# A change to a kernel

A Trainium2 kernel in Tile for eight cores. Each change is traced through the code before it is run; then its result is given, and at the end why.

## The reference

~~~python
import numpy as np
import jax
import jax.numpy as jnp
def _softmax(x, axis=-1):
    return jax.nn.softmax(x, axis=axis)
def _gelu(x):
    return jax.nn.gelu(x, approximate=True)
def _silu(x):
    return jax.nn.silu(x)
def _sigmoid(x):
    return jax.nn.sigmoid(x)
def _layernorm(x, axis=-1, eps=1e-05):
    m = jnp.mean(x, axis=axis, keepdims=True)
    v = jnp.var(x, axis=axis, keepdims=True)
    return (x - m) / jnp.sqrt(v + eps)
def _scatter_add(tgt, idx, src, axis=0):
    return tgt.at[idx].add(src)
def _segment_sum(src, seg, n):
    return jax.ops.segment_sum(src, seg, n)
kernel_name = 'mk_prb_d1_jaxref_r8_bd8a87'
def setup_float32(seed: int=0):
    np.random.seed(seed)
    _w = jnp.asarray
    def _L0_attn_setup():
        import jax, jax.numpy as jnp
        import numpy as np
        N_EMBD = 128
        BLOCK_SIZE = 256
        B = 8
        LN_EPS = 1e-05
        def _mlp(x, W1, b1, W2, b2):
            h = jax.nn.gelu(x @ W1 + b1, approximate=False)
            return h @ W2 + b2
        key = jax.random.key(0)
        ks = jax.random.split(key, 14)
        C = N_EMBD
        std = 0.02
        d = {'x': jax.random.normal(ks[0], (B, BLOCK_SIZE, C), dtype=jnp.float32)}
        names = ['q', 'k', 'v']
        i = 1
        for n in names:
            d[f'W1{n}'] = jax.random.normal(ks[i], (C, C), dtype=jnp.float32) * std
            i += 1
            d[f'b1{n}'] = jnp.zeros((C,), dtype=jnp.float32)
            d[f'W2{n}'] = jax.random.normal(ks[i], (C, C), dtype=jnp.float32) * std
            i += 1
            d[f'b2{n}'] = jnp.zeros((C,), dtype=jnp.float32)
        d['ln_w'] = jnp.ones((C,), dtype=jnp.float32)
        d['ln_b'] = jnp.zeros((C,), dtype=jnp.float32)
        return d
    _L0_attn_in = _L0_attn_setup()
    def _L0_ffn_setup():
        import jax, jax.numpy as jnp
        import numpy as np
        D = 128
        E = 12
        HS = 2 * D
        HR = 3 * D
        TAU = 1.5
        def _geglu(h):
            a, g = jnp.split(h, 2, axis=-1)
            return a * jax.nn.gelu(g, approximate=False)
        key = jax.random.key(0)
        ks = jax.random.split(key, 12)
        def xavier(k, shape):
            fan_in, fan_out = (shape[-2], shape[-1])
            lim = jnp.sqrt(6.0 / (fan_in + fan_out))
            return jax.random.uniform(k, shape, jnp.float32, -lim, lim)
        x = jax.random.normal(ks[0], (2, 128, D), jnp.float32)
        Ws1 = xavier(ks[1], (D, 2 * HS))
        bs1 = jnp.zeros((2 * HS,), jnp.float32)
        Ws2 = xavier(ks[2], (HS, D))
        bs2 = jnp.zeros((D,), jnp.float32)
        We1 = xavier(ks[3], (E, D, 2 * HR))
        be1 = jnp.zeros((E, 2 * HR), jnp.float32)
        We2 = xavier(ks[4], (E, HR, D))
        be2 = jnp.zeros((E, D), jnp.float32)
        Wr = xavier(ks[5], (D, E))
        br = jnp.zeros((E,), jnp.float32)
        return {'x': x, 'Ws1': Ws1, 'bs1': bs1, 'Ws2': Ws2, 'bs2': bs2, 'We1': We1, 'be1': be1, 'We2': We2, 'be2': be2, 'Wr': Wr, 'br': br}
    _L0_ffn_in = _L0_ffn_setup()
    _d = {'L0_attn_x': _L0_attn_in['x'], 'L0_attn_W1q': _L0_attn_in['W1q'], 'L0_attn_b1q': _L0_attn_in['b1q'], 'L0_attn_W2q': _L0_attn_in['W2q'], 'L0_attn_b2q': _L0_attn_in['b2q'], 'L0_attn_W1k': _L0_attn_in['W1k'], 'L0_attn_b1k': _L0_attn_in['b1k'], 'L0_attn_W2k': _L0_attn_in['W2k'], 'L0_attn_b2k': _L0_attn_in['b2k'], 'L0_attn_W1v': _L0_attn_in['W1v'], 'L0_attn_b1v': _L0_attn_in['b1v'], 'L0_attn_W2v': _L0_attn_in['W2v'], 'L0_attn_b2v': _L0_attn_in['b2v'], 'L0_attn_ln_w': _L0_attn_in['ln_w'], 'L0_attn_ln_b': _L0_attn_in['ln_b'], 'L0_ffn_Ws1': _L0_ffn_in['Ws1'], 'L0_ffn_bs1': _L0_ffn_in['bs1'], 'L0_ffn_Ws2': _L0_ffn_in['Ws2'], 'L0_ffn_bs2': _L0_ffn_in['bs2'], 'L0_ffn_We1': _L0_ffn_in['We1'], 'L0_ffn_be1': _L0_ffn_in['be1'], 'L0_ffn_We2': _L0_ffn_in['We2'], 'L0_ffn_be2': _L0_ffn_in['be2'], 'L0_ffn_Wr': _L0_ffn_in['Wr'], 'L0_ffn_br': _L0_ffn_in['br']}
    _x0 = _d['L0_attn_x']
    _d['L0_attn_x'] = jax.random.normal(jax.random.fold_in(jax.random.key(0), 1), (8, 512, 128), dtype=_x0.dtype)
    del _x0
    return _d
def reference_float32(L0_attn_x, L0_attn_W1q, L0_attn_b1q, L0_attn_W2q, L0_attn_b2q, L0_attn_W1k, L0_attn_b1k, L0_attn_W2k, L0_attn_b2k, L0_attn_W1v, L0_attn_b1v, L0_attn_W2v, L0_attn_b2v, L0_attn_ln_w, L0_attn_ln_b, L0_ffn_Ws1, L0_ffn_bs1, L0_ffn_Ws2, L0_ffn_bs2, L0_ffn_We1, L0_ffn_be1, L0_ffn_We2, L0_ffn_be2, L0_ffn_Wr, L0_ffn_br):
    def _L0_attn_ref(x, W1q, b1q, W2q, b2q, W1k, b1k, W2k, b2k, W1v, b1v, W2v, b2v, ln_w, ln_b):
        import jax, jax.numpy as jnp
        import numpy as np
        N_EMBD = 128
        BLOCK_SIZE = 256
        B = 8
        LN_EPS = 1e-05
        def _mlp(x, W1, b1, W2, b2):
            h = jax.nn.gelu(x @ W1 + b1, approximate=False)
            return h @ W2 + b2
        Bsz, T, C = x.shape
        q = _mlp(x, W1q, b1q, W2q, b2q)
        k = _mlp(x, W1k, b1k, W2k, b2k)
        v = _mlp(x, W1v, b1v, W2v, b2v)
        scale = np.sqrt(N_EMBD * BLOCK_SIZE).astype(np.float32)
        scores = jnp.einsum('bid,bjd->bij', q, k) / scale
        mask = jnp.tril(jnp.ones((T, T), dtype=scores.dtype))
        scores = scores * mask
        out = jnp.einsum('bij,bjd->bid', scores, v)
        mu = jnp.mean(out, axis=-1, keepdims=True)
        var = jnp.mean(jnp.square(out - mu), axis=-1, keepdims=True)
        out = (out - mu) * jax.lax.rsqrt(var + LN_EPS) * ln_w + ln_b
        return out
    def _L0_ffn_ref(x, Ws1, bs1, Ws2, bs2, We1, be1, We2, be2, Wr, br):
        import jax, jax.numpy as jnp
        import numpy as np
        D = 128
        E = 12
        HS = 2 * D
        HR = 3 * D
        TAU = 1.5
        def _geglu(h):
            a, g = jnp.split(h, 2, axis=-1)
            return a * jax.nn.gelu(g, approximate=False)
        B, T, Dm = x.shape
        xf = x.reshape(-1, Dm)
        ys = _geglu(xf @ Ws1 + bs1) @ Ws2 + bs2
        logits = (xf @ Wr + br) / TAU
        top_val, top_idx = jax.lax.top_k(logits, 2)
        top_w = jax.nn.softmax(top_val, axis=-1)
        onehot = jax.nn.one_hot(top_idx, E, dtype=x.dtype)
        w = jnp.einsum('nke,nk->ne', onehot, top_w)
        h = jnp.einsum('nd,edh->enh', xf, We1) + be1[:, None, :]
        act = _geglu(h)
        yE = jnp.einsum('enh,ehd->end', act, We2) + be2[:, None, :]
        yr = jnp.einsum('end,ne->nd', yE, w)
        return (ys + yr).reshape(B, T, Dm)
    x = L0_attn_x
    xn = _layernorm(x, axis=-1)
    x = x + _L0_attn_ref(xn, L0_attn_W1q, L0_attn_b1q, L0_attn_W2q, L0_attn_b2q, L0_attn_W1k, L0_attn_b1k, L0_attn_W2k, L0_attn_b2k, L0_attn_W1v, L0_attn_b1v, L0_attn_W2v, L0_attn_b2v, L0_attn_ln_w, L0_attn_ln_b) + _L0_ffn_ref(xn, L0_ffn_Ws1, L0_ffn_bs1, L0_ffn_Ws2, L0_ffn_bs2, L0_ffn_We1, L0_ffn_be1, L0_ffn_We2, L0_ffn_be2, L0_ffn_Wr, L0_ffn_br)
    return x
_drawn_inputs = setup_float32
def setup_float32(seed=0):
    import zlib
    import numpy as np
    out = dict(_drawn_inputs(seed))
    spreads = {'L0_attn_b1q': (0.0, 0.1),
     'L0_attn_b2q': (0.0, 0.1),
     'L0_attn_b1k': (0.0, 0.1),
     'L0_attn_b2k': (0.0, 0.1),
     'L0_attn_b1v': (0.0, 0.1),
     'L0_attn_b2v': (0.0, 0.1),
     'L0_attn_ln_w': (1.0, 0.2),
     'L0_attn_ln_b': (0.0, 0.1),
     'L0_ffn_bs1': (0.0, 0.1),
     'L0_ffn_bs2': (0.0, 0.1),
     'L0_ffn_be1': (0.0, 0.272),
     'L0_ffn_be2': (0.0, 0.1),
     'L0_ffn_br': (0.0, 0.1)}
    factors = {'L0_attn_W1v': 2.769}
    for name, (base, spread) in spreads.items():
        noise = np.random.default_rng([zlib.crc32(name.encode()), seed]).standard_normal(out[name].shape)
        drawn = base * np.exp(spread * noise) if base else spread * noise
        out[name] = jnp.asarray(drawn.astype(out[name].dtype))
    for name, factor in factors.items():
        out[name] = (out[name] * factor).astype(out[name].dtype)
    return out
def setup_inputs():
    return {k: jnp.asarray(v).astype(jnp.bfloat16) for k, v in setup_float32(0).items()}
def reference(**inputs):
    out = reference_float32(**{k: v.astype(jnp.float32) for k, v in inputs.items()})
    return jax.tree.map(lambda v: v.astype(jnp.bfloat16), out)
~~~

## The kernel

This version passes the check below. Parts that the changes do not touch are left out, as marked.

~~~python
import numpy as np
import concourse.bass as bass
import concourse.replica_groups as rg
from concourse import mybir
from concourse.ap import dram_disjoint_views
from concourse.libnrt import PhysicalAddress
BF = mybir.dt.bfloat16
F32 = mybir.dt.float32
AF = mybir.ActivationFunctionType
OP = mybir.AluOpType
ET = mybir.EngineType
E = 12
C = 128
TAU = 1.5
SCALE = float(1.0 / np.sqrt(np.float32(128 * 256)))
WIN = ((0, 64), (0, 96), (32, 128), (64, 128))
REACH = ((0, 1), (0, 1, 2), (1, 2, 3), (2, 3))
X = 32
def input_shard_spec():
    return {"L0_attn_x": (("core_a", "core_b", "hbm"), None, None)}
def _rank_phys(arm, r):
    return rg.logical_to_physical_core_id(arm.logical - arm.logical % 8 + r, arm.node_id_4)
def kernel(tc, ins, outs):
    nc = tc.nc
    out = outs[0]
    A = {k[len("L0_attn_"):]: v for k, v in ins.items() if k.startswith("L0_attn_")}
    Fn = {k[len("L0_ffn_"):]: v for k, v in ins.items() if k.startswith("L0_ffn_")}
    v, s, g, t_, sy = nc.vector, nc.scalar, nc.gpsimd, nc.tensor, nc.sync
# ... lines 29 to 33 left out
    ):
        def pt(name, tag=None, shape=(128, 512), dt=F32):
            return pp.tile(list(shape), dt, name=name, tag="bank", bufs=6)
        ordered = tc.manual_schedule(engines={ET.PE, ET.Activation, ET.DVE, ET.Pool, ET.SP})
        ordered.__enter__()
        x = cp.tile([128, 4, 128], BF, name="x")
        sy.dma_start(out=x[:].rearrange("p (u j) d -> p u j d", j=2), in_=A["x"][0].rearrange("(u p j) d -> p u j d", p=128, j=2))
        be1 = cp.tile([128, 768], BF, name="be1")
        rows = cp.tile([128, 128], BF, name="rows")
        brows = cp.tile([128, 128], BF, name="brows")
        onesb = cp.tile([128, 128], BF, name="onesb")
        mhalf = cp.tile([128, 4], F32, name="mhalf")
        nones = cp.tile([128, 128], BF, name="nones")
        P = wp.tile([128, 4, 6, 128, 2], BF, name="P")
# ... lines 48 to 57 left out
        Px = wp.tile([128, 2, 128], BF, name="Px")
        ax = wp.tile([128, 3, 128], BF, name="ax")
        offs = cp.tile([128, 5, E], BF, name="offs")
        thr = cp.tile([128, 9], F32, name="thr")
        BD = cp.tile([128, 4, 128], BF, name="BD")
        wcat = cp.tile([128, 4, 32], BF, name="wcat")
        v.memset(wcat[:], 0.0)
        v.memset(wcat[:, 0, E:E + 2], 1.0)
        zero = onesb[:].unsqueeze(1)
        s.activation(out=be1[:].rearrange("p (a b) -> p a b", b=128), in_=zero.to_broadcast([128, 6, 128]), func=AF.Copy, scale=0.0)
        s.activation(out=BD[:], in_=zero.to_broadcast([128, 4, 128]), func=AF.Copy, scale=0.0)
        s.activation(out=ax[:], in_=zero.to_broadcast([128, 3, 128]), func=AF.Copy, scale=0.0)
        R = {n: k for k, n in enumerate(("b1v", "b1q", "b1k", "b2q", "b2k", "bs1"))}
        B = {"b2v": 0}
        def load_row(eng, n, src):
            k = src[:].shape[0] // 128
            tile, r = (rows, R[n]) if n in R else (brows, B[n])
            eng.dma_start(out=tile[r:r + k, :], in_=src[:].rearrange("(r p) -> r p", p=128))
        Wr = cp.tile([128, E], BF, name="Wr")
        br = cp.tile([128, E], BF, name="br")
        W = {n: cp.tile([128, 128], BF, name=n) for n in ("W1q", "W1k", "W1v", "W2q", "W2k", "W2v")}
        sy.dma_start(out=Wr[:], in_=Fn["Wr"][:, :])
        sy.dma_start(out=br[:], in_=Fn["br"][:].partition_broadcast(128))
# ... lines 81 to 88 left out
        sy.dma_start(out=be1[0:E, :], in_=Fn["be1"][:, :])
        Ws1 = cp.tile([128, 2, 2, 128], BF, name="Ws1")
        sy.dma_start(out=Ws1[:], in_=Fn["Ws1"][:, :].rearrange("d (k j p) -> d k j p", k=2, j=2))
        W1 = cp.tile([128, E, 2, 128, 3], BF, name="W1")
        W2 = cp.tile([128, E, 3, 128], BF, name="W2")
        Ws2 = cp.tile([128, 2, 128], BF, name="Ws2")
        lnw = cp.tile([128, 128], BF, name="lnw")
        def load_w1(a, b):
            sy.dma_start(out=W1[:, a:b], in_=Fn["We1"][a:b].rearrange("e d (k p j) -> d e k p j", k=2, j=3))
        def load_w2(a, b):
            sy.dma_start(out=W2[:, a:b], in_=Fn["We2"][a:b].rearrange("e (p j) d -> p e j d", j=3))
        load_w1(0, 2)
        load_w2(0, 2)
        sy.dma_start(out=Ws2[:], in_=Fn["Ws2"][:, :].rearrange("(j p) d -> p j d", j=2))
        sy.dma_start(out=lnw[:], in_=A["ln_w"][:].partition_broadcast(128))
# ... lines 104 to 110 left out
        for t in range(4):
            sy.dma_start(out=BD[32 * t:32 * t + E, t, :], in_=Fn["be2"][:, :])
        for k, src in enumerate((Fn["bs2"], A["ln_b"])):
            sy.dma_start(out=BD[E + k:E + k + 1, :, :], in_=src[:].rearrange("(o k d) -> o k d", o=1, k=1).to_broadcast([1, 4, 128]))
        W1x = cp.tile([128, 2, 128, 3], BF, name="W1x")
        W2x = cp.tile([128, 3, 128], BF, name="W2x")
        idx = wp.tile([128, 8], mybir.dt.uint32, name="idx")
        warm = cp.tile([128, 4], F32, name="warm")
        s.activation(out=warm[:], in_=mhalf[:], func=AF.Gelu)
        ident = cp.tile([128, 128], BF, name="ident")
        g.affine_select(out=ident[:], in_=onesb[:], pattern=[[-1, 128]], compare_op=OP.is_equal, fill=0.0, base=0, channel_multiplier=1)
        mle = cp.tile([128, 128], BF, name="mle")
        g.affine_select(out=mle[:], in_=onesb[:], pattern=[[1, 128]], compare_op=OP.is_ge, fill=0.0, base=0, channel_multiplier=-1)
        iotaT = cp.tile([128, 512], BF, name="iotaT")
# ... lines 125 to 127 left out
        own = cp.tile([128, 128], BF, name="own")
        v.scalar_tensor_tensor(out=own[:], in0=ident[:], scalar=129.0, in1=mle[:], op0=OP.mult, op1=OP.subtract)
        cen = cp.tile([128, 128], BF, name="cen")
        v.scalar_tensor_tensor(out=cen[:], in0=onesb[:], scalar=-1.0 / 128, in1=ident[:], op0=OP.mult, op1=OP.add)
        dummy = pt("dummy")
        def spin(n):
            for _ in range(n):
                t_.matmul(dummy[:], lhsT=onesb[:], rhs=nones[:].unsqueeze(1).to_broadcast([128, 4, 128]), start=True, stop=True)
# ... lines 136 to 138 left out
        whl = wp.tile([128, 2, E], BF, name="whl")
        s.copy(out=whl[:, 0, :], in_=smp[:, 0:E])
# ... lines 141 to 143 left out
        xT = wp.tile([128, 512], BF, name="xT")
        s.copy(out=xT[:], in_=xTp[:].rearrange("p t c -> p (t c)"))
        acc = [pp.tile([128, 2, 128], F32, name="acc%d" % u, tag="acc", bufs=2) for u in range(2)]
# ... lines 147 to 149 left out
        st1 = wp.tile([128, 4, 6], F32, name="st1")
        mv1 = wp.tile([128, 4, 2], F32, name="mv1")
        ve1 = wp.tile([128, 4], F32, name="ve1")
        rstd1 = wp.tile([128, 4], F32, name="rstd1")
        bve = wp.tile([128, 4, E], F32, name="bve")
        def stats_of(u):
            for t in (2 * u, 2 * u + 1):
                v.bn_stats(out=st1[:, t, :], in_=x[:, t, :])
            for t in (2 * u, 2 * u + 1):
                v.bn_aggr(out=mv1[:, t, :], in_=st1[:, t, :])
            hs = slice(2 * u, 2 * u + 2)
            v.tensor_scalar(out=ve1[:, hs], in0=mv1[:, hs, 1], scalar1=1e-5, scalar2=None, op0=OP.add)
            g.tensor_tensor(out=rstd1[:, hs], in0=ve1[:, hs], in1=mhalf[:, hs], op=OP.pow)
        def bve_of(u):
            hs = slice(2 * u, 2 * u + 2)
            v.tensor_tensor(out=bve[:, hs], in0=ve1[:, hs].unsqueeze(2).to_broadcast([128, 2, E]), in1=br[:].unsqueeze(1).to_broadcast([128, 2, E]), op=OP.mult)
# ... lines 166 to 174 left out
        cat = cp.tile([128, 4, E, 2], BF, name="cat")
        g.iota(cat[:, :, :, 0:1], pattern=[[128, 4], [0, E], [0, 1]], base=-256, channel_multiplier=1, allow_small_or_imprecise_dtypes=True)
        pcol = cp.tile([128, 1], F32, name="pcol")
# ... lines 178 to 184 left out
        cmpv = cp.tile([128, 2, 128, 2], BF, name="cmpv")
        def selr(n):
            return ident[:, B[n]:B[n] + 1].to_broadcast([128, 128])
        nmr1 = wp.tile([128, 4], F32, name="nmr1")
        brs = wp.tile([128, 4, E], F32, name="brs")
        z = wp.tile([128, 4, E], F32, name="z")
        m8 = wp.tile([128, 4, 8], F32, name="m8")
        top = wp.tile([128, 4, 2, E], BF, name="top")
        rk = wp.tile([128, 4, E], BF, name="rk")
        dn = wp.tile([128, 2, E], F32, name="dn")
        xn = wp.tile([128, 4, 128], BF, name="xn")
        xnT = wp.tile([128, 512], BF, name="xnT")
        xnTp = [pt("xnTp%d" % u, shape=(128, 2, 128), dt=BF) for u in range(2)]
        M = top[:, :, 1, :]
        def brs_of(u):
            hs = slice(2 * u, 2 * u + 2)
            v.tensor_tensor(out=brs[:, hs], in0=bve[:, hs], in1=rstd1[:, hs].unsqueeze(2).to_broadcast([128, 2, E]), op=OP.mult)
        def nmr_of(u):
            hs = slice(2 * u, 2 * u + 2)
            v.scalar_tensor_tensor(out=nmr1[:, hs], in0=mv1[:, hs, 0], scalar=-1.0, in1=rstd1[:, hs], op0=OP.mult, op1=OP.mult)
        def z_of(u):
            hs = slice(2 * u, 2 * u + 2)
            v.tensor_tensor(out=z[:, hs], in0=lgp[u][:], in1=brs[:, hs], op=OP.add)
        def max_of(u):
            for t in (2 * u, 2 * u + 1):
                v.max(out=m8[:, t, :], in_=z[:, t, :])
        def top_of(u):
            hs = slice(2 * u, 2 * u + 2)
            v.tensor_tensor(out=top[:, hs], in0=z[:, hs].unsqueeze(2).to_broadcast([128, 2, 2, E]), in1=m8[:, hs, 0:2].unsqueeze(3).to_broadcast([128, 2, 2, E]), op=OP.is_ge)
        def xn_of(t):
            s.activation(out=xn[:, t, :], in_=x[:, t, :], func=AF.Identity, bias=nmr1[:, t:t + 1], scale=rstd1[:, t:t + 1])
        def xn_transpose(t):
            t_.transpose(xnTp[t // 2][:, t % 2, :], xn[:, t, :], ident[:])
        def xnT_evac(u):
            s.copy(out=xnT[:, 256 * u:256 * u + 256], in_=xnTp[u][:].rearrange("p t c -> p (t c)"))
        def build_p(t):
            a, b = WIN[t]
            v.tensor_tensor(
                out=P[:, t, :, a:b, :],
                in0=rk[:, t, :].rearrange("p (g e) -> p g e", e=2).unsqueeze(2).to_broadcast([128, 6, b - a, 2]),
                in1=cmpv[:, t // 2, a:b, :].unsqueeze(1).to_broadcast([128, 6, b - a, 2]),
                op=OP.is_equal,
            )
# ... lines 228 to 268 left out
        s.copy(out=dn[:], in_=dnp[:])
# ... lines 270 to 274 left out
        dz = wp.tile([128, 4], F32, name="dz")
        g.tensor_tensor(out=dz[:], in0=m8[:, :, 0], in1=m8[:, :, 1], op=OP.subtract)
        dr = wp.tile([128, 4], F32, name="dr")
        g.tensor_tensor(out=dr[:], in0=dz[:], in1=rstd1[:], op=OP.mult)
        th = wp.tile([128, 4], F32, name="th")
# ... lines 280 to 282 left out
        bcol = wp.tile([128, 16], F32, name="bcol")
        s.copy(out=bcol[:], in_=btp[:])
        bep = pt("bep", shape=(128, 6, E), dt=BF)
# ... lines 286 to 289 left out
        becol = wp.tile([128, 6, E], F32, name="becol")
        bqs = wp.tile([128, 1], F32, name="bqs")
        g.tensor_scalar(out=bqs[:], in0=bcol[:, R["b2q"]:R["b2q"] + 1], scalar1=SCALE, scalar2=None, op0=OP.mult)
        w2 = wp.tile([128, 4], F32, name="w2")
        g.tensor_scalar(out=w2[:], in0=th[:], scalar1=-0.5, scalar2=0.5, op0=OP.mult, op1=OP.add)
        e1t = wp.tile([128, 4, E], F32, name="e1t")
        g.tensor_tensor(out=e1t[:], in0=top[:, :, 0, :], in1=th[:].unsqueeze(2).to_broadcast([128, 4, E]), op=OP.mult)
        mw = wp.tile([128, 4, E], F32, name="mw")
# ... lines 298 to 300 left out
        msk = cp.tile([128, 2, 2, 128], BF, name="msk")
# ... lines 302 to 304 left out
        def bc(n, k=0):
            return bcol[:, R[n] + k:R[n] + k + 1]
        hps, hT = {}, {}
        def hid(n):
            hps[n] = pt("h" + n)
            t_.matmul(hps[n][:], lhsT=W["W1" + n][:], rhs=xnT[:], start=True, stop=True)
        def hid_gelu(n):
            hT[n] = wp.tile([128, 512], BF, name="hT" + n)
            s.activation(out=hT[n][:], in_=hps[n][:], func=AF.Gelu, bias=bc("b1" + n))
        xg = wp.tile([128, E, C], BF, name="xg")
        xgp = {}
        def gather(ch, ts):
            if ch not in xgp:
                xgp[ch] = pt("xgp%d" % ch, shape=(128, 6, 32, 2))
            need = REACH[ch]
            for t in ts:
                t_.matmul(xgp[ch][:], lhsT=xn[:, t, :], rhs=P[:, t, :, 32 * ch:32 * ch + 32, :], start=t == need[0], stop=t == need[-1])
        def copy(eng, o, i):
            (eng.copy if eng is s else eng.tensor_copy)(out=o, in_=i)
        def gather_evac(ch, eng):
            copy(eng, xg[:, :, 32 * ch:32 * ch + 32].rearrange("p (g e) c -> p g c e", e=2), xgp[ch][:])
        wTb = {}
        wT = wp.tile([128, 128], BF, name="wT")
        def w_transpose():
            wTb[0] = pt("wTp", shape=(128, 128), dt=BF)
            t_.transpose(wTb[0][:], wcat[:].rearrange("p t e -> p (t e)"), ident[:])
        def w_evac(eng):
            copy(eng, wT[:], wTb[0][:])
        def acc_bias():
            for u in range(2):
                t_.matmul(acc[u][:], lhsT=wT[:], rhs=BD[:, 2 * u:2 * u + 2, :], start=False, stop=False)
        qT = wp.tile([128, 512], BF, name="qT")
        kT = wp.tile([128, 512], BF, name="kT")
        vv = wp.tile([128, 4, 128], BF, name="vv")
        qkv = {}
        def v_mm():
            vps = qkv["v"] = pt("vps")
            t_.matmul(vps[:], lhsT=selr("b2v"), rhs=brows[:].unsqueeze(1).to_broadcast([128, 4, 128]), start=True, stop=False)
            for t in range(4):
                t_.matmul(vps[:, t * 128:(t + 1) * 128], lhsT=hT["v"][:, t * 128:(t + 1) * 128], rhs=W["W2v"][:], start=False, stop=t == 3)
        def v_evac(eng):
            copy(eng, vv[:].rearrange("p t d -> p (t d)"), qkv["v"][:])
        def qk_mm(n):
            qkv[n] = pt(n + "ps")
            t_.matmul(qkv[n][:], lhsT=W["W2" + n][:], rhs=hT[n][:], start=True, stop=True)
        def q_evac(eng):
            if eng is s:
                s.activation(out=qT[:], in_=qkv["q"][:], func=AF.Identity, bias=bqs[:], scale=SCALE)
            else:
                v.tensor_scalar(out=qT[:], in0=qkv["q"][:], scalar1=SCALE, scalar2=bqs[:], op0=OP.mult, op1=OP.add)
        def k_evac(eng):
            if eng is s:
                s.activation(out=kT[:], in_=qkv["k"][:], func=AF.Identity, bias=bc("b2k"))
            else:
                v.tensor_scalar(out=kT[:], in0=qkv["k"][:], scalar1=bc("b2k"), scalar2=None, op0=OP.add)
        tkb = {}
        def slots(es):
            if not tkb:
                tkb[0] = pt("tkp", shape=(128, E, 2))
            tkp = tkb[0]
            for e in es:
                for t in range(4):
                    t_.matmul(tkp[:, e, :], lhsT=P[:, t, e // 2, :, e % 2], rhs=cat[:, t, e, :], start=t == 0, stop=t == 3)
        tk = wp.tile([128, E, 2], F32, name="tk")
        hg, ha, gg, ac, y, PT = {}, {}, {}, {}, {}, {}
        def Hg(e):
            hg[e] = pt("hg", shape=(128, 3, C))
            for j in range(3):
                t_.matmul(hg[e][:, j, :], lhsT=W1[:, e, 1, :, j], rhs=xg[:, e, :], start=True, stop=True)
        def Ha(e):
            ha[e] = pt("ha", shape=(128, 4, C))
            for j in range(3):
                t_.matmul(ha[e][:, j, :], lhsT=W1[:, e, 0, :, j], rhs=xg[:, e, :], start=True, stop=True)
        def G(e, j):
            if e not in gg:
                gg[e] = rp.tile([128, 3, C], BF, name="gg", bufs=4)
            s.activation(out=gg[e][:, j, :], in_=hg[e][:, j, :], func=AF.Gelu, bias=becol[:, 3 + j, e:e + 1])
        def Mu(e, j):
            if e not in ac:
                ac[e] = rp.tile([128, 3, C], BF, name="ac", bufs=4)
            v.scalar_tensor_tensor(out=ac[e][:, j, :], in0=ha[e][:, j, :], scalar=becol[:, j, e:e + 1], in1=gg[e][:, j, :], op0=OP.add, op1=OP.mult)
        def Y(e):
            yp = ha[e][:, 3, :]
            for j in range(3):
                t_.matmul(yp, lhsT=ac[e][:, j, :], rhs=W2[:, e, j, :], start=j == 0, stop=j == 2)
        def weigh(eng, o, i, w):
            if eng is s:
                s.activation(out=o, in_=i, func=AF.Copy, scale=w)
            else:
                v.tensor_scalar(out=o, in0=i, scalar1=w, scalar2=None, op0=OP.mult)
        def Ye(e, eng):
            y[e] = wp.tile([128, 128], BF, name="y%d" % e)
            weigh(eng, y[e][:], ha[e][:, 3, :], tk[:, e, 1:2])
        def T(e, eng):
            PT[e] = wp.tile([128, 512], BF, name="PT%d" % e)
            eng.tensor_scalar(out=PT[e][:], in0=iotaT[:], scalar1=tk[:, e, 0:1], scalar2=None, op0=OP.is_equal)
        def Co(e, u, stop):
            for j in range(2):
                t = 2 * u + j
                t_.matmul(acc[u][:, j, :], lhsT=PT[e][:, t * 128:(t + 1) * 128], rhs=y[e][:], start=False, stop=stop and j == 1)
        ST, scp = {}, {}
        def score(j):
            n = 512 - 256 * (j // 2)
            scp[j] = pt("sc%d" % j)
            t_.matmul(scp[j][:, 0:n], lhsT=kT[:, j * 128:(j + 1) * 128], rhs=qT[:, 512 - n:], start=True, stop=True)
        def score_mask(j):
            ST[j] = wp.tile([128, 512 - 256 * (j // 2)], BF, name="ST%d" % j)
            v.tensor_tensor(out=ST[j][:, 0:256], in0=scp[j][:, 0:256], in1=msk[:, j % 2].rearrange("p a b -> p (a b)"), op=OP.mult)
        def score_rest(j, eng):
            copy(eng, ST[j][:, 256:512], scp[j][:, 256:512])
        st2 = wp.tile([128, 4, 6], F32, name="st2")
        mv2 = wp.tile([128, 4, 2], F32, name="mv2")
        ow = wp.tile([128, 4, 128], BF, name="ow")
        ve2 = wp.tile([128, 4], F32, name="ve2")
        on = wp.tile([128, 4, 128], BF, name="on")
        rstd2 = wp.tile([128, 4], F32, name="rstd2")
        nmr2 = wp.tile([128, 4], F32, name="nmr2")
        ops = {}
        def attend():
            ops[0] = pt("ops")
            for i in range(4):
                js = range(2) if i < 2 else range(4)
                for j in js:
                    o = (i - 2 * (j // 2)) * 128
                    t_.matmul(ops[0][:, i * 128:(i + 1) * 128], lhsT=ST[j][:, o:o + 128], rhs=vv[:, j, :], start=j == 0, stop=j == js[-1])
        def ln2_stats():
            for t in range(4):
                v.bn_stats(out=st2[:, t, :], in_=ops[0][:, t * 128:(t + 1) * 128])
            for t in range(4):
                v.bn_aggr(out=mv2[:, t, :], in_=st2[:, t, :])
            v.tensor_scalar(out=ve2[:], in0=mv2[:, :, 1], scalar1=1e-5, scalar2=None, op0=OP.add)
        def ln2_rstd():
            g.tensor_tensor(out=rstd2[:], in0=ve2[:], in1=mhalf[:], op=OP.pow)
            nmu = wp.tile([128, 4], F32, name="nmu")
            g.tensor_scalar(out=nmu[:], in0=mv2[:, :, 0], scalar1=-1.0, scalar2=None, op0=OP.mult)
            g.tensor_tensor(out=nmr2[:], in0=nmu[:], in1=rstd2[:], op=OP.mult)
        def ln2_norm(t, eng):
            if eng is v:
                v.tensor_scalar(out=on[:, t, :], in0=ops[0][:, t * 128:(t + 1) * 128], scalar1=rstd2[:, t:t + 1], scalar2=nmr2[:, t:t + 1], op0=OP.mult, op1=OP.add)
                return
            s.activation(out=on[:, t, :], in_=ops[0][:, t * 128:(t + 1) * 128], func=AF.Identity, bias=nmr2[:, t:t + 1], scale=rstd2[:, t:t + 1])
        def ln2_weigh():
            g.tensor_tensor(out=ow[:], in0=on[:], in1=lnw[:].unsqueeze(1).to_broadcast([128, 4, 128]), op=OP.mult)
        def ln2_add(u):
            t_.matmul(acc[u][:], lhsT=ident[:], rhs=ow[:, 2 * u:2 * u + 2], start=False, stop=False)
        xp = {}
        mm = wp.tile([128, 16], F32, name="mm")
        over = wp.tile([128, 9], F32, name="over")
        flag = wp.tile([128, 1], F32, name="flag")
        idxf = wp.tile([128, 1], F32, name="idxf")
        oh = wp.tile([128, E], BF, name="oh")
        eqx = wp.tile([128, 1], BF, name="eqx")
        moh = wp.tile([128, 2, E], BF, name="moh")
        zz = wp.tile([128, 2, 3, E], F32, name="zz")
        rw = wp.tile([128, 2, 3], BF, name="rw")
        xgx = wp.tile([128, X], BF, name="xgx")
        tkx = wp.tile([128, 2], F32, name="tkx")
        gx = wp.tile([128, 3, X], BF, name="gx")
        yx = wp.tile([128, 128], BF, name="yx")
        PTx = wp.tile([128, 512], BF, name="PTx")
        def fullest():
            v.max(out=mm[:, 0:8], in_=cnt[:, 4])
            v.max_index(out=idx[:], in_max=mm[:, 0:8], in_values=cnt[:, 4])
            v.max(out=mm[:, 8:16], in_=cnt[:, 0:4].rearrange("p a e -> p (a e)"))
            v.scalar_tensor_tensor(out=over[:], in0=mm[:, 0:9], scalar=1.0, in1=thr[:], op0=OP.mult, op1=OP.is_gt, accum_out=flag[:])
        def x_load():
            reg = nc.values_load(idx[0:1, 0:1], engines=[ET.SP], min_val=0, max_val=E - 1)
            sy.dma_start(out=W1x[:], in_=Fn["We1"][bass.ds(reg, 1)].rearrange("e d (k p j) -> d (e k) p j", k=2, j=3))
            sy.dma_start(out=W2x[:], in_=Fn["We2"][bass.ds(reg, 1)].rearrange("e (p j) d -> p (e j) d", j=3))
        def x_pick():
            g.memset(Px[:], 0.0)
            g.tensor_copy(out=idxf[:], in_=idx[:, 0:1])
            g.tensor_scalar(out=oh[:], in0=iotaT[:, 256:256 + E], scalar1=idxf[:], scalar2=None, op0=OP.is_equal)
            g.tensor_tensor(out=moh[:], in0=M[:, 2:4], in1=oh[:].unsqueeze(1).to_broadcast([128, 2, E]), op=OP.mult)
            g.tensor_scalar(out=eqx[:], in0=pcol[:], scalar1=idxf[:], scalar2=None, op0=OP.is_equal)
            for t in range(2):
                g.tensor_tensor(out=zz[:, t, 0:2], in0=cat[:, 2 + t].rearrange("p e k -> p k e"), in1=oh[:].unsqueeze(1).to_broadcast([128, 2, E]), op=OP.mult)
        def x_place():
            v.scalar_tensor_tensor(out=zz[:, :, 2], in0=dn[:], scalar=1.0, in1=moh[:], op0=OP.subtract, op1=OP.mult)
            with nc.allow_low_precision("one term of each sum is not 0"):
                v.tensor_reduce(out=rw[:], in_=zz[:], axis=mybir.AxisListType.X, op=OP.add)
            v.tensor_tensor(out=Px[:, :, 0:X], in0=iotaT[:, 256 - X:256].unsqueeze(1).to_broadcast([128, 2, X]), in1=rw[:, :, 2].unsqueeze(2).to_broadcast([128, 2, X]), op=OP.is_equal)
        def x_gather():
            b = xp["g"] = pt("xpg", shape=(128, X + 2))
            for t in range(2):
                t_.matmul(b[:, 0:X], lhsT=xn[:, 2 + t, :], rhs=Px[:, t, 0:X], start=t == 0, stop=t == 1)
            for t in range(2):
                t_.matmul(b[:, X:X + 2], lhsT=Px[:, t, :], rhs=rw[:, t, 0:2], start=t == 0, stop=t == 1)
        def x_evac(eng):
            copy(eng, xgx[:], xp["g"][:, 0:X])
            copy(eng, tkx[:], xp["g"][:, X:X + 2])
        def x_hid():
            b = xp["h"] = pt("xph", shape=(128, 6 * X + 128))
            for k in (1, 0):
                for j in range(3):
                    o = b[:, (3 * k + j) * X:(3 * k + j + 1) * X]
                    t_.matmul(o, lhsT=be1[:].rearrange("e (k p j) -> e k p j", k=2, j=3)[:, k, :, j], rhs=eqx[:].to_broadcast([128, X]), start=True, stop=False)
                    t_.matmul(o, lhsT=W1x[:, k, :, j], rhs=xgx[:], start=False, stop=True)
        def x_gelu():
            s.activation(out=gx[:].rearrange("p j c -> p (j c)"), in_=xp["h"][:, 3 * X:6 * X], func=AF.Gelu)
        def x_mul():
            v.tensor_tensor(out=ax[:, :, 0:X], in0=xp["h"][:, 0:3 * X].rearrange("p (j c) -> p j c", j=3), in1=gx[:], op=OP.mult)
        def x_out():
            o = xp["h"][:, 6 * X:]
            for j in range(3):
                t_.matmul(o, lhsT=ax[:, j, :], rhs=W2x[:, j, :], start=j == 0, stop=j == 2)
        def x_yevac(eng):
            weigh(eng, yx[:], xp["h"][:, 6 * X:], tkx[:, 1:2])
        def x_T(eng):
            eng.tensor_scalar(out=PTx[:], in0=iotaT[:], scalar1=tkx[:, 0:1], scalar2=None, op0=OP.is_equal)
        def x_co(u, stop):
            for j in range(2):
                t = 2 * u + j
                t_.matmul(acc[u][:, j, :], lhsT=PTx[:, t * 128:(t + 1) * 128], rhs=yx[:], start=False, stop=stop and j == 1)
        def spill(tail):
            fl = nc.values_load(flag[0:1, 0:1].bitcast(mybir.dt.int32), engines=[ET.PE, ET.Activation, ET.DVE], min_val=0, max_val=2 ** 31 - 1, skip_runtime_bounds_check_because="only compared with 0")
            with tc.If(fl > 0, preferred_fallthrough_block=False) as cmp:
                rest = wp.tile([128, 4, E], F32, name="rest")
                inx = wp.tile([128, 2, 2], F32, name="inx")
                for t, (a, b) in enumerate(WIN):
                    v.tensor_scalar(out=rest[:, t], in0=rk[:, t], scalar1=float(129 - b if t < 2 else a + 1), scalar2=None, op0=OP.is_lt)
                v.tensor_tensor(out=rest[:], in0=rest[:], in1=M, op=OP.mult)
                v.tensor_scalar(out=inx[:, 0], in0=rw[:, :, 2], scalar1=-0.5, scalar2=None, op0=OP.is_lt)
                v.tensor_scalar(out=inx[:, 1], in0=rw[:, :, 2], scalar1=-0.5 - X, scalar2=None, op0=OP.is_gt)
                v.tensor_tensor(out=inx[:, 0], in0=inx[:, 0], in1=inx[:, 1], op=OP.mult)
                ohx = wp.tile([128, 2, E], F32, name="ohx")
                v.tensor_tensor(out=ohx[:], in0=oh[:].unsqueeze(1).to_broadcast([128, 2, E]), in1=inx[:, 0].unsqueeze(2).to_broadcast([128, 2, E]), op=OP.mult)
                v.tensor_tensor(out=rest[:, 2:4], in0=rest[:, 2:4], in1=ohx[:], op=OP.subtract)
                v.tensor_tensor(out=rest[:], in0=rest[:], in1=cat[:, :, :, 1], op=OP.mult)
                fg = wp.tile([128, 512], BF, name="fg")
                fa = wp.tile([128, 3, 512], BF, name="fa")
                fy = wp.tile([128, 4, 128], BF, name="fy")
                for e in range(E):
                    for j in range(3):
                        pg, pa = pt("fpg"), pt("fpa")
                        t_.matmul(pg[:], lhsT=W1[:, e, 1, :, j], rhs=xnT[:], start=True, stop=True)
                        t_.matmul(pa[:], lhsT=W1[:, e, 0, :, j], rhs=xnT[:], start=True, stop=True)
                        s.activation(out=fg[:], in_=pg[:], func=AF.Gelu, bias=becol[:, 3 + j, e:e + 1])
                        v.scalar_tensor_tensor(out=fa[:, j], in0=pa[:], scalar=becol[:, j, e:e + 1], in1=fg[:], op0=OP.add, op1=OP.mult)
                    py = pt("fpy", shape=(128, 4, 128))
                    for t in range(4):
                        for j in range(3):
                            t_.matmul(py[:, t], lhsT=fa[:, j, t * 128:(t + 1) * 128], rhs=W2[:, e, j, :], start=j == 0, stop=j == 2)
                    v.tensor_tensor(out=fy[:], in0=py[:], in1=rest[:, :, e].unsqueeze(2).to_broadcast([128, 4, 128]), op=OP.mult)
                    for u in range(2):
                        t_.matmul(acc[u][:], lhsT=ident[:], rhs=fy[:, 2 * u:2 * u + 2], start=False, stop=False)
                tail()
            with cmp.Else():
                tail()
        shp, sa, sg = {}, {}, {}
        def sh(j, k):
            shp[j, k] = pt("sh%d%d" % (j, k))
            t_.matmul(shp[j, k][:], lhsT=Ws1[:, k, j, :], rhs=xnT[:], start=True, stop=True)
        def sh_gelu(j):
            sg[j] = wp.tile([128, 512], BF, name="sg%d" % j)
            s.activation(out=sg[j][:], in_=shp[j, 1][:], func=AF.Gelu, bias=bc("bs1", 2 + j))
        def sh_mul(j):
            sa[j] = wp.tile([128, 512], BF, name="sa%d" % j)
            v.scalar_tensor_tensor(out=sa[j][:], in0=shp[j, 0][:], scalar=bc("bs1", j), in1=sg[j][:], op0=OP.add, op1=OP.mult)
        def sh_add(j, u):
            for t in (2 * u, 2 * u + 1):
                t_.matmul(acc[u][:, t - 2 * u, :], lhsT=sa[j][:, t * 128:(t + 1) * 128], rhs=Ws2[:, j, :], start=False, stop=False)
        res = [wp.tile([128, 2, 128], BF, name="res%d" % u) for u in range(2)]
        fullest()
        x_load()
        hid("v")
        s.copy(out=becol[:], in_=bep[:])
        hid("q")
        hid_gelu("v")
        hid("k")
        sh(1, 1)
        sh(0, 0)
        hid_gelu("q")
        x_pick()
        v_mm()
        hid_gelu("k")
        w_transpose()
        gather(1, (0, 1))
        w_evac(v)
        sh_gelu(1)
        gather(1, (2,))
        slots(range(2))
        qk_mm("k")
        gather_evac(1, v)
        v_evac(s)
        slots(range(2, E))
        x_place()
        k_evac(s)
        sh(0, 1)
        v.tensor_copy(out=tk[:], in_=tkb[0][:])
        gather(0, (0, 1))
        T(3, v)
        sh_gelu(0)
        T(5, g)
        gather(3, (2,))
        T(8, v)
        gather(3, (3,))
        T(9, v)
        qk_mm("q")
        gather_evac(0, s)
        T(7, v)
        x_gather()
        gather_evac(3, v)
        sh(1, 0)
        q_evac(s)
        gather(2, (1,))
        sh_mul(0)
        gather(2, (2,))
        T(1, g)
        x_evac(s)
        gather(2, (3,))
        score(2)
        score(0)
        sh_mul(1)
        gather_evac(2, s)
        score(3)
        sh_add(0, 0)
        sh_add(0, 1)
        score(1)
        score_mask(3)
        Hg(1)
        x_T(g)
        score_mask(2)
        sh_add(1, 1)
        Ha(1)
        score_mask(1)
        G(1, 0)
        Hg(2)
        G(1, 1)
        sh_add(1, 0)
        score_mask(0)
        Hg(6)
        G(1, 2)
        Mu(1, 0)
        score_rest(1, s)
        score_rest(0, v)
        Ha(6)
        G(6, 0)
        T(4, g)
        Hg(0)
        Mu(1, 2)
        G(6, 1)
        Ha(0)
        Mu(6, 0)
        G(6, 2)
        Mu(6, 1)
        G(0, 0)
        attend()
        G(0, 1)
        Mu(6, 2)
        G(0, 2)
        Mu(0, 0)
        G(2, 0)
        Mu(0, 1)
        T(0, g)
        G(2, 1)
        Hg(9)
        Mu(0, 2)
        Y(6)
        G(2, 2)
        Mu(1, 1)
        G(9, 0)
        Y(0)
        ln2_stats()
        Ha(9)
        G(9, 1)
        Y(1)
        Ye(0, s)
        G(9, 2)
        acc_bias()
        T(10, g)
        Ye(1, s)
        x_hid()
        Ye(6, s)
        Hg(10)
        Mu(9, 1)
        Ha(10)
        x_gelu()
        Mu(9, 0)
        Co(0, 0, False)
        G(10, 0)
        Co(1, 1, False)
        Mu(9, 2)
        Hg(11)
        G(10, 1)
        Co(1, 0, False)
        x_mul()
        G(10, 2)
        ln2_rstd()
        Co(0, 1, False)
        Mu(10, 0)
        Y(9)
        G(11, 0)
        Mu(10, 1)
        x_out()
        G(11, 1)
        Hg(7)
        Ye(9, v)
        G(11, 2)
        x_yevac(v)
        G(7, 0)
        Ha(2)
        Mu(10, 2)
        Hg(4)
        G(7, 1)
        x_co(1, False)
        T(11, g)
        Mu(2, 1)
        G(7, 2)
        Y(10)
        Mu(2, 0)
        ln2_norm(0, s)
        Ha(11)
        x_co(0, False)
        Ye(10, v)
        Ha(4)
        G(4, 0)
        Mu(11, 0)
        Co(9, 1, False)
        G(4, 1)
        Co(9, 0, False)
        Mu(11, 2)
        Hg(8)
        G(4, 2)
        Co(10, 1, False)
        Mu(4, 0)
        ln2_norm(1, s)
        Co(10, 0, False)
        T(6, g)
        Mu(11, 1)
        Ha(8)
        G(8, 0)
        Mu(4, 2)
        G(8, 1)
        Y(11)
        Mu(2, 2)
        G(8, 2)
        Mu(8, 0)
        Ye(11, s)
        Y(2)
        Mu(8, 1)
        ln2_norm(2, s)
        Ha(7)
        Mu(8, 2)
        Co(11, 1, False)
        T(2, g)
        Ye(2, s)
        Hg(5)
        Mu(4, 1)
        Co(6, 1, False)
        ln2_norm(3, s)
        Mu(7, 1)
        Y(8)
        Y(4)
        G(5, 0)
        Mu(7, 0)
        Ha(5)
        G(5, 1)
        Ye(8, v)
        Co(6, 0, False)
        Co(11, 0, False)
        Ye(4, s)
        Mu(7, 2)
        Hg(3)
        G(5, 2)
        Mu(5, 0)
        Ha(3)
        ln2_weigh()
        Co(8, 0, False)
        Mu(5, 1)
        G(3, 0)
        Co(2, 0, False)
        Co(4, 1, False)
        G(3, 1)
        Mu(5, 2)
        Co(8, 1, False)
        Co(4, 0, False)
        G(3, 2)
        Mu(3, 0)
        Y(7)
        Mu(3, 1)
        Co(2, 1, False)
        Y(5)
        Mu(3, 2)
        Ye(7, s)
        ln2_add(1)
        ln2_add(0)
        Ye(5, v)
        Y(3)
        Co(7, 0, False)
        Co(5, 1, False)
        Ye(3, v)
        def tail():
            Co(5, 0, False)
            Co(7, 1, False)
            Co(3, 0, True)
            v.tensor_copy(out=res[0][:], in_=acc[0][:])
            Co(3, 1, True)
            s.copy(out=res[1][:], in_=acc[1][:])
        spill(tail)
        ordered.__exit__(None, None, None)
        every = [wp.tile([128, 8, 2, 128], BF, name="every%d" % u) for u in range(2)]
# ... lines 807 to 830 left out
~~~

## The check

Each version is built for the chip and then run in the instruction-level simulator with its race detector on. The run must end, and the outputs must be finite and agree with the reference within bounds. A version can fail by a data race, a semaphore race, a deadlock, NaN or inf, wrong values, a read of memory that it has not written, or a refusal by the build. The simulator fills memory that was never written with NaN and refuses most reads of bytes that still belong to an earlier tile. Tile gives a tile its slot at its first write; tiles of one tag take their slots in the order in which the code first writes them, while other ready work may be reordered; a deadlock over slots is found when the kernel is built.

## Change 1, to the kernel above

~~~diff
--- before.py
+++ after.py
@@ -64,9 +64,6 @@
         v.memset(wcat[:], 0.0)
         v.memset(wcat[:, 0, E:E + 2], 1.0)
         zero = onesb[:].unsqueeze(1)
-        s.activation(out=be1[:].rearrange("p (a b) -> p a b", b=128), in_=zero.to_broadcast([128, 6, 128]), func=AF.Copy, scale=0.0)
-        s.activation(out=BD[:], in_=zero.to_broadcast([128, 4, 128]), func=AF.Copy, scale=0.0)
-        s.activation(out=ax[:], in_=zero.to_broadcast([128, 3, 128]), func=AF.Copy, scale=0.0)
         R = {n: k for k, n in enumerate(("b1v", "b1q", "b1k", "b2q", "b2k", "bs1"))}
         B = {"b2v": 0}
         def load_row(eng, n, src):
@@ -117,6 +114,7 @@
         idx = wp.tile([128, 8], mybir.dt.uint32, name="idx")
         warm = cp.tile([128, 4], F32, name="warm")
         s.activation(out=warm[:], in_=mhalf[:], func=AF.Gelu)
+        s.activation(out=be1[:].rearrange("p (a b) -> p a b", b=128), in_=zero.to_broadcast([128, 6, 128]), func=AF.Copy, scale=0.0)
         ident = cp.tile([128, 128], BF, name="ident")
         g.affine_select(out=ident[:], in_=onesb[:], pattern=[[-1, 128]], compare_op=OP.is_equal, fill=0.0, base=0, channel_multiplier=1)
         mle = cp.tile([128, 128], BF, name="mle")
@@ -143,6 +141,8 @@
             t_.transpose(xTp[:, t, :], x[:, t, :], ident[:])
         xT = wp.tile([128, 512], BF, name="xT")
         s.copy(out=xT[:], in_=xTp[:].rearrange("p t c -> p (t c)"))
+        s.activation(out=BD[:], in_=zero.to_broadcast([128, 4, 128]), func=AF.Copy, scale=0.0)
+        s.activation(out=ax[:], in_=zero.to_broadcast([128, 3, 128]), func=AF.Copy, scale=0.0)
         acc = [pp.tile([128, 2, 128], F32, name="acc%d" % u, tag="acc", bufs=2) for u in range(2)]
         for u in range(2):
             t_.matmul(acc[u][:], lhsT=ident[:], rhs=x[:, 2 * u:2 * u + 2, :], start=True, stop=False)
@@ -565,241 +565,241 @@
             for t in (2 * u, 2 * u + 1):
                 t_.matmul(acc[u][:, t - 2 * u, :], lhsT=sa[j][:, t * 128:(t + 1) * 128], rhs=Ws2[:, j, :], start=False, stop=False)
         res = [wp.tile([128, 2, 128], BF, name="res%d" % u) for u in range(2)]
+        hid("k")
+        s.copy(out=becol[:], in_=bep[:])
+        hid("q")
+        hid_gelu("k")
+        gather(0, (0, 1))
+        sh(1, 1)
+        hid_gelu("q")
+        hid("v")
+        qk_mm("k")
+        sh_gelu(1)
         fullest()
         x_load()
-        hid("v")
-        s.copy(out=becol[:], in_=bep[:])
-        hid("q")
+        gather(3, (2,))
+        slots(range(2))
+        slots(range(2, E))
         hid_gelu("v")
-        hid("k")
-        sh(1, 1)
-        sh(0, 0)
-        hid_gelu("q")
+        k_evac(v)
         x_pick()
+        gather_evac(0, s)
+        qk_mm("q")
+        v.tensor_copy(out=tk[:], in_=tkb[0][:])
         v_mm()
-        hid_gelu("k")
+        T(3, v)
+        q_evac(s)
+        T(1, v)
+        T(0, g)
+        gather(3, (3,))
+        x_place()
         w_transpose()
         gather(1, (0, 1))
-        w_evac(v)
-        sh_gelu(1)
+        v_evac(s)
+        T(5, v)
+        score(1)
+        gather_evac(3, s)
+        T(6, v)
         gather(1, (2,))
-        slots(range(2))
-        qk_mm("k")
-        gather_evac(1, v)
-        v_evac(s)
-        slots(range(2, E))
-        x_place()
-        k_evac(s)
+        score(3)
+        score_mask(1)
+        w_evac(s)
+        score(0)
+        T(7, g)
+        gather_evac(1, s)
+        T(8, v)
+        gather(2, (1,))
+        gather(2, (2,))
+        score_mask(0)
+        score_rest(1, s)
+        gather(2, (3,))
+        score_mask(3)
+        sh(1, 0)
+        gather_evac(2, s)
         sh(0, 1)
-        v.tensor_copy(out=tk[:], in_=tkb[0][:])
-        gather(0, (0, 1))
-        T(3, v)
+        score_rest(0, v)
+        score(2)
+        sh_mul(1)
+        x_gather()
+        T(2, g)
         sh_gelu(0)
-        T(5, g)
-        gather(3, (2,))
-        T(8, v)
-        gather(3, (3,))
-        T(9, v)
-        qk_mm("q")
-        gather_evac(0, s)
-        T(7, v)
-        x_gather()
-        gather_evac(3, v)
-        sh(1, 0)
-        q_evac(s)
-        gather(2, (1,))
-        sh_mul(0)
-        gather(2, (2,))
-        T(1, g)
-        x_evac(s)
-        gather(2, (3,))
-        score(2)
-        score(0)
-        sh_mul(1)
-        gather_evac(2, s)
-        score(3)
-        sh_add(0, 0)
-        sh_add(0, 1)
-        score(1)
-        score_mask(3)
+        Hg(0)
+        Ha(0)
+        score_mask(2)
+        G(0, 0)
+        Hg(3)
+        G(0, 1)
+        x_evac(v)
+        Ha(3)
+        Mu(0, 0)
+        G(0, 2)
+        attend()
+        Mu(0, 1)
+        G(3, 0)
+        T(10, g)
+        Mu(0, 2)
+        G(3, 1)
+        G(3, 2)
+        Mu(3, 0)
+        Hg(2)
+        Mu(3, 1)
+        sh_add(1, 0)
+        Ha(2)
+        Mu(3, 2)
+        G(2, 0)
+        Hg(6)
+        G(2, 1)
+        ln2_stats()
+        Y(0)
+        sh_add(1, 1)
+        G(2, 2)
+        Y(3)
+        x_T(g)
+        G(6, 0)
+        Ha(6)
+        Ye(0, s)
+        Ye(3, s)
+        Hg(7)
+        G(6, 1)
+        Mu(6, 0)
+        Co(0, 0, False)
+        G(6, 2)
+        Ha(7)
+        Mu(2, 2)
+        G(7, 0)
+        Co(3, 0, False)
+        ln2_rstd()
+        Co(0, 1, False)
+        Mu(6, 1)
+        G(7, 1)
+        Hg(8)
+        Mu(6, 2)
+        Co(3, 1, False)
+        G(7, 2)
+        Mu(7, 0)
+        G(8, 0)
+        acc_bias()
+        Mu(7, 1)
+        G(8, 1)
+        x_hid()
+        Mu(7, 2)
+        G(8, 2)
+        Y(6)
+        Mu(2, 1)
+        T(4, g)
+        x_gelu()
+        Y(7)
+        Mu(2, 0)
+        ln2_norm(0, s)
+        Ha(8)
+        Ye(6, v)
+        Y(2)
+        ln2_norm(1, s)
+        x_mul()
+        Ye(7, v)
+        Hg(11)
+        ln2_norm(2, s)
+        Co(6, 1, False)
+        Mu(8, 2)
+        Co(6, 0, False)
+        ln2_norm(3, s)
+        Co(7, 1, False)
+        Mu(8, 0)
+        Ha(11)
+        T(9, g)
+        Mu(8, 1)
+        G(11, 0)
+        Co(7, 0, False)
+        x_out()
+        Ye(2, v)
+        G(11, 1)
+        Hg(5)
+        G(11, 2)
+        Mu(11, 0)
+        Y(8)
+        Ha(5)
+        x_yevac(s)
+        Mu(11, 1)
+        Co(2, 0, False)
+        G(5, 0)
+        Mu(11, 2)
+        Hg(10)
+        G(5, 1)
+        Ha(10)
+        Ye(8, v)
+        ln2_weigh()
+        x_co(1, False)
+        G(5, 2)
+        Mu(5, 0)
+        x_co(0, False)
+        Y(11)
+        G(10, 0)
+        Mu(5, 1)
+        Co(8, 1, False)
+        G(10, 1)
+        Hg(4)
+        Mu(5, 2)
+        G(10, 2)
+        Ha(4)
+        Mu(10, 0)
+        Co(8, 0, False)
+        T(11, g)
+        Ye(11, s)
+        Y(5)
+        Mu(10, 1)
+        G(4, 0)
+        ln2_add(0)
+        Mu(10, 2)
         Hg(1)
-        x_T(g)
-        score_mask(2)
-        sh_add(1, 1)
+        G(4, 1)
         Ha(1)
-        score_mask(1)
+        Ye(5, v)
+        G(4, 2)
+        ln2_add(1)
+        Mu(4, 0)
+        Y(10)
         G(1, 0)
-        Hg(2)
+        Co(5, 0, False)
+        Mu(4, 1)
         G(1, 1)
-        sh_add(1, 0)
-        score_mask(0)
-        Hg(6)
+        Co(5, 1, False)
+        Hg(9)
+        Mu(4, 2)
+        Ye(10, s)
+        Ha(9)
+        Mu(1, 0)
         G(1, 2)
-        Mu(1, 0)
-        score_rest(1, s)
-        score_rest(0, v)
-        Ha(6)
-        G(6, 0)
-        T(4, g)
-        Hg(0)
-        Mu(1, 2)
-        G(6, 1)
-        Ha(0)
-        Mu(6, 0)
-        G(6, 2)
-        Mu(6, 1)
-        G(0, 0)
-        attend()
-        G(0, 1)
-        Mu(6, 2)
-        G(0, 2)
-        Mu(0, 0)
-        G(2, 0)
-        Mu(0, 1)
-        T(0, g)
-        G(2, 1)
-        Hg(9)
-        Mu(0, 2)
-        Y(6)
-        G(2, 2)
+        Co(11, 0, False)
+        Co(11, 1, False)
         Mu(1, 1)
         G(9, 0)
-        Y(0)
-        ln2_stats()
-        Ha(9)
+        Co(10, 0, False)
+        Y(4)
+        Mu(1, 2)
         G(9, 1)
+        Co(10, 1, False)
+        Mu(9, 0)
+        G(9, 2)
+        Co(2, 1, False)
+        sh(0, 0)
+        Mu(9, 1)
+        Ye(4, s)
         Y(1)
-        Ye(0, s)
-        G(9, 2)
-        acc_bias()
-        T(10, g)
+        Mu(9, 2)
+        Co(4, 0, False)
+        sh_mul(0)
+        Co(4, 1, False)
         Ye(1, s)
-        x_hid()
-        Ye(6, s)
-        Hg(10)
-        Mu(9, 1)
-        Ha(10)
-        x_gelu()
-        Mu(9, 0)
-        Co(0, 0, False)
-        G(10, 0)
+        Y(9)
         Co(1, 1, False)
-        Mu(9, 2)
-        Hg(11)
-        G(10, 1)
+        Ye(9, s)
         Co(1, 0, False)
-        x_mul()
-        G(10, 2)
-        ln2_rstd()
-        Co(0, 1, False)
-        Mu(10, 0)
-        Y(9)
-        G(11, 0)
-        Mu(10, 1)
-        x_out()
-        G(11, 1)
-        Hg(7)
-        Ye(9, v)
-        G(11, 2)
-        x_yevac(v)
-        G(7, 0)
-        Ha(2)
-        Mu(10, 2)
-        Hg(4)
-        G(7, 1)
-        x_co(1, False)
-        T(11, g)
-        Mu(2, 1)
-        G(7, 2)
-        Y(10)
-        Mu(2, 0)
-        ln2_norm(0, s)
-        Ha(11)
-        x_co(0, False)
-        Ye(10, v)
-        Ha(4)
-        G(4, 0)
-        Mu(11, 0)
-        Co(9, 1, False)
-        G(4, 1)
-        Co(9, 0, False)
-        Mu(11, 2)
-        Hg(8)
-        G(4, 2)
-        Co(10, 1, False)
-        Mu(4, 0)
-        ln2_norm(1, s)
-        Co(10, 0, False)
-        T(6, g)
-        Mu(11, 1)
-        Ha(8)
-        G(8, 0)
-        Mu(4, 2)
-        G(8, 1)
-        Y(11)
-        Mu(2, 2)
-        G(8, 2)
-        Mu(8, 0)
-        Ye(11, s)
-        Y(2)
-        Mu(8, 1)
-        ln2_norm(2, s)
-        Ha(7)
-        Mu(8, 2)
-        Co(11, 1, False)
-        T(2, g)
-        Ye(2, s)
-        Hg(5)
-        Mu(4, 1)
-        Co(6, 1, False)
-        ln2_norm(3, s)
-        Mu(7, 1)
-        Y(8)
-        Y(4)
-        G(5, 0)
-        Mu(7, 0)
-        Ha(5)
-        G(5, 1)
-        Ye(8, v)
-        Co(6, 0, False)
-        Co(11, 0, False)
-        Ye(4, s)
-        Mu(7, 2)
-        Hg(3)
-        G(5, 2)
-        Mu(5, 0)
-        Ha(3)
-        ln2_weigh()
-        Co(8, 0, False)
-        Mu(5, 1)
-        G(3, 0)
-        Co(2, 0, False)
-        Co(4, 1, False)
-        G(3, 1)
-        Mu(5, 2)
-        Co(8, 1, False)
-        Co(4, 0, False)
-        G(3, 2)
-        Mu(3, 0)
-        Y(7)
-        Mu(3, 1)
-        Co(2, 1, False)
-        Y(5)
-        Mu(3, 2)
-        Ye(7, s)
-        ln2_add(1)
-        ln2_add(0)
-        Ye(5, v)
-        Y(3)
-        Co(7, 0, False)
-        Co(5, 1, False)
-        Ye(3, v)
+        sh_add(0, 1)
+        sh_add(0, 0)
         def tail():
-            Co(5, 0, False)
-            Co(7, 1, False)
-            Co(3, 0, True)
+            Co(9, 0, True)
             v.tensor_copy(out=res[0][:], in_=acc[0][:])
-            Co(3, 1, True)
+            Co(9, 1, True)
             s.copy(out=res[1][:], in_=acc[1][:])
         spill(tail)
         ordered.__exit__(None, None, None)
~~~

### Trace

**Step 1. Hunks in order.**
- Hunk 1 removes three ScalarE zeroings (`scale=0.0`) of SBUF tiles `be1` [128,768], `BD` [128,4,128] and `ax` [128,3,128].
- Hunk 2 puts the `be1` zeroing after the `warm` Gelu.
- Hunk 3 puts the `BD` and `ax` zeroings after the `xT` copy.
- Hunk 4 reorders the main schedule: PSUM tag "bank" (6 slots), rings `gg` and `ac` (4 each), the `acc` accumulations, evacuation engines, and a `tail` that ends on expert 9.

**Step 2. `be1`: who else writes it, and when?**
The old order was zero the whole tile, then `sy.dma_start(out=be1[0:E, :], in_=Fn["be1"][:, :])`. That load stayed where it was, just before `Ws1`. The zeroing now stands after `s.activation(out=warm[:], ...)`, which the code reaches after the `Ws1`, `W1`, `W2`, `BD` and `W1x` lines. Its output is `be1[:]` viewed as [128,6,128], so it covers partitions 0 to 127 and all 768 columns, rows 0..11 included.

Could the two be unordered, making a race? Both are accesses to one tile. Tile records the write after write in code order, so the ScalarE write waits for the DMA. Manual scheduling fixes engine order and does not drop these dependencies.

The result is definite: rows 0..11 are loaded and then replaced by 1.0 * 0.0 = 0. No printed line loads `be1` again.

**Step 3. Readers of `be1`.**
`x_hid` uses `lhsT=be1[:].rearrange(...)[:, k, :, j]` with `rhs=eqx`, so the extra expert's bias becomes 0. `becol` is copied from `bep`, a [128,6,E] bf16 PSUM tile whose producer lines are left out. Its shape matches transposes of `be1`, but that is not printed. The printed reader alone loses the bias for the overflow slots. If `bep` comes from `be1` after the zeroing, all twelve experts lose it as well.

**Step 4. `BD`.**
The loads are `sy.dma_start(out=BD[32 * t:32 * t + E, t, :], in_=Fn["be2"])` for t = 0..3, into partitions 0-11, 32-43, 64-75 and 96-107. Then come rows 12 and 13 from `bs2` and `ln_b`. All six DMAs precede `W1x`, and the new `s.activation(out=BD[:], ...)` comes after `xT`, later in code. It therefore waits for them and writes zero over all 128 partitions.

The only printed reader is `acc_bias`: `t_.matmul(acc[u][:], lhsT=wT[:], rhs=BD[:, 2*u:2*u+2, :], start=False, stop=False)`. For u = 0 and u = 1 it now adds exactly 0. Missing from every output element are `bs2`, `ln_b` and the weighted `be2`.

**Step 5. How large is the loss?**
The setup draws `bs2`, `ln_b` and `be2` with spread 0.1 each, so they are not zeros. With two expert weights summing to 1, the missing term per column has spread about sqrt(0.01 + 0.01 + up to 0.01), roughly 0.14 to 0.17. It repeats over all 512 tokens of every core. bf16 rounding of a value near 2 is below 0.01. The bounds are not printed, but this is a systematic error well above rounding. It is finite, since zero is an ordinary value.

**Step 6. `ax`.**
Does its move do the same harm? Its other printed writer is `x_mul`, into `ax[:, :, 0:X]`, far later. The zeroing still precedes it, and columns 32..127 stay 0 for `x_out`. This one is harmless.

**Step 7. Does a slot deadlock come first?**
The bank order is hk, hq, xgp0, sh11, hv, kps, xgp3, tkp, qps, vps, wTp, xgp1, sc1, sc3, sc0, xgp2, sh10, sh01, sc2, xpg, hg0, ha0, hg3, ha3, ops, and on.
- Early: at `tkp` the holders may be xgp0, hv, kps, xgp3. `hid_gelu("v")` and `k_evac(v)` need nothing later from PE than `hid("v")` and `qk_mm("k")`.
- At `sh(0, 1)`: sc1, sc3, sc0, xgp2 and sh10 are held. sc1 goes after `score_mask(1)` and `score_rest(1, s)`, both ahead of anything that needs sh01.
- At `Hg(6)`: ha0, ha3, ops, hg2, ha2 and the new hg6 make six. hg3 is released by `G(3, 2)`.
- At `Ha(6)`: hg2 is released by `G(2, 2)`, which stands before `G(6, 0)` on ScalarE.
- At `Hg(7)`: `Ye(0, s)` follows `Y(0)`, already issued on PE.
- At `x_hid`: ops, ha2, ha6, ha7, hg8 and xph make six, after `G(7, 2)` frees hg7.
- At `Hg(11)`: `Ye(6, v)` frees ha6; `Y(6)` is earlier on PE.
- Late: `Hg(1)` needs `Ye(11, s)` or hg10's release, and `Y(11)` is earlier. `sh(0, 0)` comes when few are held.

Each release depends only on earlier PE work. Tiles held over from the left-out lines cannot be counted here.

**Step 8. The rings of four.**
`ac` is first written in the order 0, 3, 6, 2, 7, 8, 11, 5, 10, 4, 1, 9. ac7 needs `Y(0)`, ac8 needs `Y(3)`, and ac11 needs `Y(6)`; all are earlier on PE. `gg` runs 0, 3, 2, 6, 7, 8, 11. gg11 needs expert 6's last `Mu(6, 2)`, which waits for `Ha(6)` and `G(6, 2)`, both early. No cycle appears.

**Step 9. Reads before writes and missing sums.**
`T` occurs for all twelve experts and each comes after `tk`. `x_gather` comes after `x_place`, and `x_T` after `x_evac`. `acc_bias` follows `w_evac(s)`. `attend` follows all four masks and both rests. Every `Co(e, u)` occurs once: expert 2 has u = 0 then the late u = 1, and expert 9 is in `tail` with `stop` on the last. Both `sh_add(0, u)` come after `sh_mul(0)`. The new `k_evac(v)` and `score` operands are legal: VectorE takes one PSUM input and the output is SBUF.

**Step 10. Weighing.**
The reordered schedule shows no cycle, race or unwritten read in the printed lines. Two moved zeroings are certain on every schedule to erase loaded biases: `BD` for every token, and `be1` besides. The run should end with finite outputs that lack `ln_b`, `bs2` and `be2`. The forecast is wrong values, with a small residue for a deadlock hidden by the left-out tiles.

Verdict before the run: it gives wrong values (chance of passing: 3 in 100).

### Result

The version gave wrong values.

~~~text
AssertionError: relative error 1.435616e-01 > 2e-2
assert 0.1435615999420954 < 0.02
~~~

## Trying a fix

Steps 2 and 4 found this: the late zeroings erase the loaded `BD` and `be1`, hence relative error 1.435616e-01 against 2e-2. Each zeroing must precede its own loads; placing it directly there keeps it later than originally. The `ax` move stays.

~~~diff
--- before.py
+++ after.py
@@ -84,4 +84,5 @@
         for n in ("W2q", "W2k", "W2v"):
             sy.dma_start(out=W[n][:], in_=A[n][:, :])
+        s.activation(out=be1[:].rearrange("p (a b) -> p a b", b=128), in_=zero.to_broadcast([128, 6, 128]), func=AF.Copy, scale=0.0)
         sy.dma_start(out=be1[0:E, :], in_=Fn["be1"][:, :])
         Ws1 = cp.tile([128, 2, 2, 128], BF, name="Ws1")
@@ -106,4 +107,5 @@
         load_w2(9, 12)
         load_w1(10, 12)
+        s.activation(out=BD[:], in_=zero.to_broadcast([128, 4, 128]), func=AF.Copy, scale=0.0)
         for t in range(4):
             sy.dma_start(out=BD[32 * t:32 * t + E, t, :], in_=Fn["be2"][:, :])
@@ -115,5 +117,4 @@
         warm = cp.tile([128, 4], F32, name="warm")
         s.activation(out=warm[:], in_=mhalf[:], func=AF.Gelu)
-        s.activation(out=be1[:].rearrange("p (a b) -> p a b", b=128), in_=zero.to_broadcast([128, 6, 128]), func=AF.Copy, scale=0.0)
         ident = cp.tile([128, 128], BF, name="ident")
         g.affine_select(out=ident[:], in_=onesb[:], pattern=[[-1, 128]], compare_op=OP.is_equal, fill=0.0, base=0, channel_multiplier=1)
@@ -142,5 +143,4 @@
         xT = wp.tile([128, 512], BF, name="xT")
         s.copy(out=xT[:], in_=xTp[:].rearrange("p t c -> p (t c)"))
-        s.activation(out=BD[:], in_=zero.to_broadcast([128, 4, 128]), func=AF.Copy, scale=0.0)
         s.activation(out=ax[:], in_=zero.to_broadcast([128, 3, 128]), func=AF.Copy, scale=0.0)
         acc = [pp.tile([128, 2, 128], F32, name="acc%d" % u, tag="acc", bufs=2) for u in range(2)]
~~~

Each load now waits for the zeroing of its tile and writes last, so `acc_bias` and `x_hid` read the biases, with zeros in the unused rows. No tile or slot is added, and the reordered schedule is untouched. What remains is a second value error that the missing biases hid, or a left-out line between the old and new places that uses `be1` or `BD`; both are unlikely. Chance of passing: 93 in 100.

The patched version passed the check.

The run confirms that zeroing `be1` and `BD` before their loads restores the values; the patched version was not run on a chip. It cures the fault, but gives up the places the change chose for both zeroings. The six `BD` loads could instead have moved behind the late zeroing. The two moves were not run apart. Calling a conflicting left-out line unlikely was a guess, which the run bears out.

## Why change 1 failed

The deciding rule, that a later write of the same bytes in code order waits for the earlier one, is the tile framework's; the order itself is in the code. Before the change, both full-tile zeroings stood ahead of the loads, so the loaded rows were written last and stayed. A chip would compute the same wrong values (not run), because the synchronised program itself overwrites the biases.

The trace in hindsight. The forecast was right. Steps 2 and 4 decided it, by following the writers of `be1` and `BD` in code order.

Step 7's count at `Hg(6)` holds: the seven bank tiles from hg0 to ha2 come before hg6, and with hg0 released by `G(0, 2)`, which the step leaves unsaid, and hg3 by `G(3, 2)`, the five that remain and hg6 fill the six slots.

The first result settles the doubt about a slot deadlock: the build and run finished. The patched version passed with the reordered schedule unchanged, so that schedule hid no second fault that the check finds. Step 3's `bep` rested on left-out lines and stays open, as does each bias's share of the error.

To carry over. When a full-tile zeroing is moved in a kernel whose dependencies follow code order, list every load or other write of that tile whose values must stay and check that each still comes after the zeroing.
